# A change to a kernel

A Trainium2 kernel in raw Bass. Each change is traced through the code before it is run; then its result is given, and at the end why.

## The inputs

From the reference program:

~~~python
kernel_name = 'mk_seq_postln_d1_jaxref_r4_0c1eed'
~~~

The reference program's inputs, by name, type and shape:

~~~text
L0_attn_x: float32 [2, 2048, 256]
L0_attn_Wd: float32 [256, 256]
L0_attn_bd: float32 [256]
L0_attn_Wi: float32 [256, 256]
L0_attn_bi: float32 [256]
L0_attn_gamma: float32 [256]
L0_attn_beta: float32 [256]
L0_ffn_Wg: float32 [8, 256]
L0_ffn_routing_bias: float32 [8]
L0_ffn_W1: float32 [8, 682, 256]
L0_ffn_W2: float32 [8, 682, 256]
L0_ffn_W3: float32 [8, 256, 682]
L0_ffn_Ws1: float32 [682, 256]
L0_ffn_Ws2: float32 [682, 256]
L0_ffn_Ws3: float32 [256, 682]
~~~

## The kernel

This version passes the check below. Parts that the changes do not touch are left out, as marked.

~~~python
from contextlib import ExitStack
import numpy as np
import concourse.bass as bass
from concourse import mybir
P = 128
ALU = mybir.AluOpType
ACT = mybir.ActivationFunctionType
F32 = mybir.dt.float32
F16 = mybir.dt.float16
U32 = mybir.dt.uint32
AX_X = mybir.AxisListType.X
I32 = mybir.dt.int32
LN_EPS = 1e-5
TT = 512
JT = TT // P
TB = 256
JB = TB // P
XS = 16.0
WS = 64.0
def dims(H, D):
    full = H // P
    rem = H - full * P
    return full, rem, D // P
class Tally:
    def __init__(self, eng, sem, per_turn=0, turn=0):
        self.eng, self.sem, self.base, self.n = eng, sem, turn * per_turn, 0
    def add(self, ins):
        self.n += 1
        return ins.then_inc(self.sem, 1)
    def wait(self):
        self.eng.wait_ge(self.sem, self.base + self.n)
def build(nc, xT, x_tok, small, wpack, out):
    E1 = wpack.shape[0]
    E = E1 - 1
    K = 4
    N, D = x_tok.shape
    B = 2
    H = 682
    FC, REM, KD = dims(H, D)
    NC = FC + 1
    NT = N // P
# ... lines 42 to 44 left out
    NS = N // TB
    S1 = 9
    S2 = NS - S1
    NR = K * N // TB + E
    MW = KD * (2 * FC + 1) * P
# ... lines 50 to 56 stand in the diff
    BIG = 32768.0
    OG, OB, OR, OC, OGW = 0, D, 2 * D, 2 * D + E, 2 * D + E + 4
    OW = OGW + KD * E
    SM = OW + 2 * KD * D
    NG = K * N // P + E
    assert small.shape[1] == SM and KD == 2 and B == 2 and JB == 2 and NG * P < BIG
    assert HVS == 4 and NC == 6
    assert NT < FIELD and NR < FIELD and (NG + 1) * FIELD ** 2 < 1 << 24
    OWN = [[], [0, 1], [2], [3], [4], [], [5, 6]]
# ... lines 66 to 73 stand in the diff
            return ctx.enter_context(nc.sbuf_tensor(name, shape, dt))
        def sem(name):
            return ctx.enter_context(nc.semaphore(name))
        sm = sb("sm", [P, SM], F32)
# ... lines 78 to 86 stand in the diff
        def jd(n):
            return work[:, n, :].rearrange("p (j d) -> p j d", j=JT)
        xt, dec, inj, st, u, zr, yb = ([v(2 * n + b) for b in range(B)]
# ... lines 90 to 96 stand in the diff
        carry = sb("carry", [P, B, KD], F32)
        stat = sb("stat", [P, 8, 6], F32)
        mv1 = [sb(f"mv1{b}", [P, JT, 2], F32) for b in range(B)]
        mv2 = [sb(f"mv2{b}", [P, JT, 2], F32) for b in range(B)]
        ve = sb("ve", [P, JT], F32)
        rs1 = [sb(f"rs1{b}", [P, JT], F32) for b in range(B)]
        rs2 = [sb(f"rs2{b}", [P, JT], F32) for b in range(B)]
        gate = sb("gate", [P, NT, E], F32)
        top = sb("top", [P, NT, 8], F32)
        topi = sb("topi", [P, NT, 8], U32)
        topf = sb("topf", [P, NT, K], F32)
        ex = sb("ex", [P, NT, E], F32)
        es = sb("es", [P, NT], F32)
        iota_e = sb("iota_e", [P, E], F32)
        iota_r = sb("iota_r", [P, 1], F32)
        mask = sb("mask", [P, NT, E], F32)
        mask_h = sb("mask_h", [P, NT, E], F16)
        seg = sb("seg", [P, E, NT], F32)
# ... lines 115 to 121 stand in the diff
        cnt_i = sb("cnt_i", [P, 3, E], I32)
        pair_n = sb("pair_n", [P, E // 2], F32)
        blocks = sb("blocks", [P, E], I32)
        pairs = sb("pairs", [P, E // 2], I32)
# ... lines 126 to 129 left out
        wshared = sb("wshared", [P, 2 * (MW + DW)], F16)
# ... lines 131 to 133 left out
        wa, w3 = zip(*[weight_set(f) for f in
                       [work[:, w * SETW:(w + 1) * SETW, :].rearrange("p n f -> p (n f)").bitcast(F16)
                        for w in range(2)] + [wshared]])
        SH = 2
        xb = ([sb(f"xb{n}", [P, 2 * KD, TB], F16) for n in range(2)]
              + [sb(f"xb_odd{n}", [P, 2 * KD, TB], F16) for n in range(2)]
              + [sb(f"xb_half{n}", [P, 2 * KD, P], F16) for n in range(2)])
        sil = sb("sil", [P, SLOTS, TB], F32)
        g32 = sb("g32", [P, SLOTS, TB], F32)
# ... lines 143 to 151 stand in the diff
        na = sb("na", [P, 8], F32)
        nb = sb("nb", [P, 8], F32)
        psA = ctx.enter_context(nc.psum_tensor("psA", [P, 4, 512], F32))
        psB = ctx.enter_context(nc.psum_tensor("psB", [P, 2, 512], F32))
        psC = ctx.enter_context(nc.psum_tensor("psC", [P, 2, 512], F32))
# ... lines 157 to 159 left out
        xT_loaded = [sem(f"xT_loaded{b}") for b in range(B)]
        x_loaded = [sem(f"x_loaded{b}") for b in range(B)]
        weights_loaded = sem("weights_loaded")
        bases_written = sem("bases_written")
# ... lines 164 to 170 stand in the diff
        dve_steps = sem("dve_steps")
        states_ready = sem("states_ready")
        states_turned = sem("states_turned")
        states_read = sem("states_read")
# ... lines 175 to 191 left out
        exps_ready = sem("exps_ready")
        route_steps = sem("route_steps")
        mask_ready = sem("mask_ready")
        ranks_ready = sem("ranks_ready")
# ... lines 196 to 202 stand in the diff
        up_weights_ready = sem("up_weights_ready")
        xb_loaded = sem("xb_loaded")
        spare_filled = sem("spare_filled")
        up_ready = sem("up_ready")
        silu_ready = sem("silu_ready")
        gated_ready = sem("gated_ready")
        gated_high_ready = sem("gated_high_ready")
        gated_low_ready = sem("gated_low_ready")
        down_ready = sem("down_ready")
# ... lines 212 to 218 stand in the diff
        out_stored = sem("out_stored")
        block = ctx.enter_context(nc.Block())
        gamma = sm[:, OG:OG + D]
        beta = sm[:, OB:OB + D]
        rb = sm[:, OR:OR + E]
        bd = sm[:, OC:OC + 2]
        bi = sm[:, OC + 2:OC + 4]
        wg = sm[:, OGW:OGW + KD * E]
        wdi = sm[:, OW:OW + 2 * KD * D].rearrange("p (w k e) -> p w k e", w=2, k=KD)
        NCONST = 12
        steps = range(NSTEP)
        def tok(s):
            return (s % B) * (N // B) + s // B * TT
        def counted(eng, sem_, value):
# ... lines 233 to 239 stand in the diff
        def expert_row(eng, e):
            word = eng.value_load(blocks[0:1, bass.ds(e, 1)], min_val=1, max_val=(NG + 1) * FIELD ** 2 - 1)
            groups = eng.snap(word & (FIELD - 1), min_val=1, max_val=NT)
            first = eng.snap((word >> FIELD_BITS) & (FIELD - 1), min_val=0, max_val=NR)
            group = eng.snap(word >> (2 * FIELD_BITS), min_val=0, max_val=NG) if eng in moves_rows else None
            return eng.snap(groups >> 1), eng.snap(groups & 1), first, group
        def pair_rows(eng, p):
            if eng in moves_rows:
                return [expert_row(eng, 2 * p + w) for w in range(2)]
            word = eng.value_load(pairs[0:1, bass.ds(p, 1)], min_val=1, max_val=(NT + 1) * FIELD ** 2 - 1)
            first = eng.snap(word & (FIELD - 1), min_val=0, max_val=NR)
            n = [eng.snap((word >> FIELD_BITS) & (FIELD - 1), min_val=1, max_val=NT),
                 eng.snap(word >> (2 * FIELD_BITS), min_val=1, max_val=NT)]
            return [(eng.snap(n[0] >> 1), eng.snap(n[0] & 1), first, None),
                    (eng.snap(n[1] >> 1), eng.snap(n[1] & 1), eng.snap(first + ((n[0] + 1) >> 1)), None)]
        def early_slot(i):
            return (S1 - i) % 2
        def late_slot(i):
            return 2 if (i - S1) % 2 == 0 else 0
        def expert_blocks(eng, w, row, run):
            full, half, first, group = row
            double = eng.snap(full >> 1)
            odd = eng.snap(full & 1)
            def rows_from(n):
                return None if group is None else group + JB * n
            with eng.If(double > 0):
                with eng.Fori(0, double) as i:
                    for slot in range(2):
                        run(TB, first + (2 * i + slot), rows_from(2 * i + slot), slot)
            with eng.If(odd > 0):
                done = eng.snap(2 * double)
                run(TB, eng.snap(first + done), None if group is None else eng.snap(group + JB * done), 2 + w)
            with eng.If(half > 0):
                run(P, eng.snap(first + full), None if group is None else eng.snap(group + JB * full), 4 + w)
        def blocks_until(eng, e):
            full, half, first, _ = expert_row(eng, e)
            return eng.snap(eng.snap(first + full) + half)
        FINISH = [[S1 + q for q in OWN[i]] + list(range(sum(EXTRA[:i]), sum(EXTRA[:i + 1]))) for i in range(S2)]
        LOTS = [i for i in range(S2) if FINISH[i]]
        ORDER = []
        for i in range(S2):
            ORDER += [q for q in dict.fromkeys([S1 + i] + FINISH[i]) if q not in ORDER]
        assert sorted(ORDER) == list(range(NS))
        def experts(eng, run, first=None):
            with eng.Fori(0, E // 2) as p:
                pair = pair_rows(eng, p)
                for w in range(2):
                    if first:
                        first(2 * p + w)
                    expert_blocks(eng, w, pair[w], lambda T, b, group, slot: run(w, T, b, group, slot))
        @block.sync
        def _(sp):
            sp.dma_start(sm[:, OW:SM], small[:, OW:SM]).then_inc(wdi_loaded, 16)
# ... lines 293 to 314 stand in the diff
                sp.dma_start(xt[s % B], xT[:, :, tok(s):tok(s) + TT]).then_inc(xT_loaded[s % B], 16)
            def load_residual(s):
                if s >= B:
                    sp.wait_ge(first_normed, s - B + 1)
                sp.dma_start(u[s % B], x_tok[tok(s):tok(s) + TT, :].rearrange("(j p) d -> p j d", p=P))\
                    .then_inc(x_loaded[s % B], 16)
            load_turned(0)
            sp.dma_start(sm[:, 0:OW], small[:, 0:OW]).then_inc(small_loaded, 16)
# ... lines 323 to 335 left out
            sp.wait_ge(y_low_ready, NSTEP)
            for i in range(1, S1):
                load_shared(i, i, early_slot(i))
# ... lines 339 to 350 stand in the diff
                        sp.wait_ge(scattered[e][i], 16 * NT // 2)
                if e < 2:
                    sp.wait_ge(pads_written[e], 16 * (E - 1 if e else 1))
                expert_blocks(sp, e % 2, expert_row(sp, e), load_rows)
            r = blocks_until(sp, E - 1)
            for i in range(S1, NS):
                load_shared(r + i, i, late_slot(i))
        @block.gpsimd
        def _(pool):
# ... lines 360 to 363 left out
            pool.affine_select(out=ident[:, :], in_=ident[:, :], compare_op=ALU.not_equal, fill=1.0, base=0,
                               pattern=[[-1, P]], channel_multiplier=1).then_inc(consts_ready, 1)
            pool.affine_select(out=tri[:, :], in_=tri[:, :], compare_op=ALU.is_gt, fill=0.0, base=0,
                               pattern=[[1, P]], channel_multiplier=-1).then_inc(consts_ready, 1)
            pool.memset(seg[:, :, 0:1], 0.0).then_inc(consts_ready, 1)
            pool.memset(ones[:, :], 1.0).then_inc(consts_ready, 1)
            pool.memset(one8[:, :], 1.0).then_inc(consts_ready, 1)
            pool.memset(zeros[:, :], 0.0).then_inc(consts_ready, 1)
            pool.memset(neg_half[:, :], -0.5).then_inc(consts_ready, 1)
            pool.memset(carry[:, :, :], 0.0).then_inc(consts_ready, 1)
            pool.memset(g_hi[:, :, :], 0.0).then_inc(consts_ready, 1)
            pool.memset(w3[SH][:, 1, FC * D:DW], 0.0).then_inc(consts_ready, 1)
            pool.iota(iota_e[:, :], pattern=[[1, E]], base=0, channel_multiplier=0,
                      allow_small_or_imprecise_dtypes=True).then_inc(consts_ready, 1)
            pool.iota(iota_r[:, :], pattern=[[P, 1]], base=0, channel_multiplier=1,
                      allow_small_or_imprecise_dtypes=True).then_inc(consts_ready, 1)
            pool.sem_inc(down_read, 1)
            pool.sem_inc(gated_ready, HVS)
            pool.sem_inc(gated_low_ready, SLOTS)
            pool.sem_inc(rows_stored, 16)
            pool.wait_ge(small_loaded, 16)
            pool.wait_ge(consts_ready, NCONST)
            t = Tally(pool, pool_steps)
            def rstd(mv, rs, mv_sem, s, rs_sem):
                pool.wait_ge(mv_sem, s + 1)
                t.add(pool.tensor_scalar(ve[:, :], mv[:, :, 1], 1.0, LN_EPS, ALU.mult, ALU.add))
# ... lines 390 to 392 left out
                pool.sem_inc(rs_sem, 1)
            def residual(s):
                b = s % B
                pool.wait_ge(x_doubled, s + 1)
                pool.tensor_tensor(u[b], u[b], beta.unsqueeze(1).to_broadcast([P, JT, D]), ALU.add)\
                    .then_inc(residual_ready, 1)
            def low_rows(s):
# ... lines 400 to 403 left out
                pool.tensor_tensor(y_hl[:, g0:g0 + JT, 1, :], low_room[:, :, :], y_hl[:, g0:g0 + JT, 0, :],
# ... lines 405 to 424 left out
            for s in steps:
# ... lines 426 to 436 left out
                if 1 <= s <= len(pieces):
                    low_part(t, SH, *pieces[s - 1])
                    if s == 4:
                        t.wait()
                        pool.sem_inc(up_weights_ready, 1)
                    if s == len(pieces):
                        t.wait()
                        pool.sem_inc(weight_set_ready, 1)
                        fetch(1)
            low_rows(NSTEP - 1)
            def convert(n, w):
                pool.wait_ge(weights_loaded, 16 * n + 16)
                t = Tally(pool, convert_steps, 3 * len(pieces) + 1, n - 1)
# ... lines 450 to 455 left out
                pool.sem_inc(weight_set_ready, 1)
# ... lines 457 to 460 left out
            for w in range(2):
                last = pool.memset(w3[w][:, 1, FC * D:DW], 0.0)
            last.then_inc(consts_ready, 1)
            pool.wait_ge(consts_ready, NCONST + 1)
# ... lines 465 to 470 stand in the diff
                    if n > 1:
# ... lines 472 to 515 stand in the diff
                    counted(pool, down_ready, done + S1)
                    convert(e + 3, e % 2)
                    if e + 4 <= E:
                        fetch(e + 4)
                if e >= E - K:
                    counted(pool, rows_stored, done * 16 + 16)
                    combine(e - (E - K))
        @block.scalar
        def _(act):
# ... lines 525 to 536 left out
            def copies(s, rest=True):
# ... lines 538 to 540 left out
                act.activation(y_hl[:, g0:g0 + JT, 0, :], yb[b], ACT.Copy, scale=XS).then_inc(y_high_ready, 1)
                if s:
                    act.wait_ge(y_low_ready, s)
                act.activation(low_room[:, :, :], yb[b], ACT.Copy, scale=XS).then_inc(y_scaled, 1)
                act.wait_ge(yT_turned, s + 1)
                act.activation(yT, psC[:, :, :], ACT.Copy).then_inc(yT_ready, 1)
                if rest:
                    copy_y(s)
            def copy_y(s):
                g0 = tok(s) // P
                act.activation(y[:, g0:g0 + JT, :], yb[s % B], ACT.Copy).then_inc(y_copied, 1)
            def twice(s):
                act.wait_ge(x_loaded[s % B], 16 * (s // B) + 16)
                act.activation(u[s % B], u[s % B], ACT.Copy, scale=2.0).then_inc(x_doubled, 1)
# ... lines 555 to 565 left out
            def ffn_block(g, T=TB, ahead=None, beside=None):
                def silu(c):
# ... lines 568 to 570 left out
                    r0 = 0 if c < FC else R2
                    act.activation(sil[r0:r0 + n, c % SLOTS, 0:T], psA[0:n, c % HVS, 0:T], ACT.Silu,
                                   scale=1.0 / (XS * WS)).then_inc(silu_ready, 1)
                def high(c):
                    act.wait_ge(gated_ready, NC * g + c + 1 + HVS)
                    n = P if c < FC else REM
                    act.activation(g_hi[0:n, c, 0:T], g32[0:n, c % SLOTS, 0:T], ACT.Copy).then_inc(gated_high_ready, 1)
# ... lines 578 to 582 left out
                for c in range(first, NC):
# ... lines 584 to 586 left out
                        high(c - first)
                        silu(c)
                    else:
                        silu(c)
# ... lines 591 to 602 stand in the diff
                    .then_inc(rows_stored, 16)
            ffn_block(0, ahead=lambda: copies(NSTEP - 1, rest=False))
            copy_y(NSTEP - 1)
            ffn_block(1)
            act.wait_ge(shifted_ready, 1)
            act.activation(ex[:, :, :], ex[:, :, :], ACT.Exp).then_inc(exps_ready, 1)
            act.activation(nmv[:, 0, 0:2], bd, ACT.Silu).then_inc(table_loaded, 1)
            act.wait_ge(table_loaded, 1)
# ... lines 611 to 617 stand in the diff
                if part == 0:
                    act.wait_ge(lot_ready, lot + 1)
                groups = list(enumerate(q * JB + j for q in FINISH[LOTS[lot]] for j in range(JB)))
                for a, n in groups[part * len(groups) // parts:(part + 1) * len(groups) // parts]:
                    act.activation(y[:, n, :], y[:, n, :], ACT.Identity, scale=nr[:, a:a + 1], bias=nb[:, a:a + 1])\
                        .then_inc(groups_normed, 1)
            def store(lot):
                act.wait_ge(groups_normed, JB * sum(len(FINISH[i]) for i in LOTS[:lot + 1]))
                pairs = FINISH[LOTS[lot]]
                for run in [[q for q in pairs if q >= S1], [q for q in pairs if q < S1]]:
                    if run:
                        q, m = run[0], len(run)
                        act.dma_start(out[q * TB:(q + m) * TB, :].rearrange("(j p) d -> p j d", p=P),
                                      y[:, q * JB:(q + m) * JB, :]).then_inc(out_stored, 16)
                        stored[0] += 1
            for i in range(S2):
                lot = LOTS.index(i - 2) if i - 2 in LOTS else None
                ffn_block(r + S1 + i, beside=None if lot is None else lambda c: norm_groups(lot, c, NC - 1))
                if lot is not None:
                    store(lot)
            for lot in [n for n, i in enumerate(LOTS) if i >= S2 - 2]:
                norm_groups(lot, 0, 1)
                store(lot)
            act.wait_ge(out_stored, 16 * stored[0])
        @block.tensor
        def _(pe):
            pe.wait_ge(wdi_loaded, 16)
            def products(s, ms=range(KD)):
                b = s % B
                pe.wait_ge(xT_loaded[b], 16 * (s // B) + 16)
                for m in ms:
                    for w in range(2):
# ... lines 650 to 652 left out
                        for k in range(KD):
                            last = pe.matmul(psA[:, q, :], wdi[:, w, k, m * P:(m + 1) * P], xt[b][:, k, :],
                                             start=(k == 0), stop=(k == KD - 1))
                        last.then_inc(products_ready, 1)
            def states(s):
                b = s % B
                pe.wait_ge(states_ready, 2 * s + 2)
                for h in range(2):
                    if s:
                        pe.wait_ge(states_read, 2 * (s - 1) + h + 1)
                    for j in range(2):
                        for m in range(KD):
                            t0 = (2 * h + j) * P
                            last = pe.transpose(psB[:, h, j * D + m * P:j * D + (m + 1) * P],
                                                st[b][:, m, t0:t0 + P], ident[:, :])
                    last.then_inc(states_turned, 1)
            def y_turned(s):
# ... lines 670 to 673 left out
                for k in range(KD):
                    for j in range(JT):
                        last = pe.transpose(psC[:, k, j * P:(j + 1) * P], yb[b][:, j, k * P:(k + 1) * P], ident[:, :])
                last.then_inc(yT_turned, 1)
            def gates(s):
                pe.wait_ge(yT_ready, s + 1)
                for j in range(JT):
                    for k in range(KD):
                        last = pe.matmul(psC[:, 0, j * E:(j + 1) * E], yT[:, k, j * P:(j + 1) * P],
                                         wg[:, k * E:(k + 1) * E], start=(k == 0), stop=(k == KD - 1))
                last.then_inc(logits_summed, 1)
# ... lines 685 to 689 left out
            def up(w, g, chunks, T=TB, slot=0):
                W = wa[w][:, :, :].rearrange("p s (k c n) -> p s k c n", k=KD, n=P)
                def side(dst, ci):
                    for k in range(KD):
                        for n, (ws, xs_) in enumerate([(0, 0), (0, 1), (1, 0)]):
                            last = pe.matmul(dst, W[:, ws, k, ci, :], xb[slot][:, KD * xs_ + k, 0:T],
                                             start=(k == 0 and n == 0), stop=(k == KD - 1 and n == 2))
                    return last
                pe.wait_ge(xb_loaded, 32 * g + 32)
                for c in chunks:
                    before = c - 4 if c >= 4 else (c + 4 if c + 4 < NC else c) - NC
                    pe.wait_ge(gated_ready, NC * g + before + 1 + HVS)
                    last = side(psA[:, c % HVS, 0:T], 2 * c)
                    if c < FC:
                        last = side(psA[:, c % HVS, TB:TB + T], 2 * c + 1)
                    last.then_inc(up_ready, 1)
            def down(w, g, T=TB):
                W3 = w3[w][:, :, :].rearrange("p s (c d) -> p s c d", d=D)
                pe.wait_ge(down_read, g + 1)
                for c in range(NC):
                    pe.wait_ge(gated_low_ready, NC * g + c + 1 + SLOTS)
                    for j in range(T // P):
                        o = psB[:, j, 0:D]
                        if c < FC:
                            for n, (a, ws) in enumerate([(g_hi, 0), (g_hi, 1), (g_lo, 0)]):
                                pe.matmul(o, a[:, c, j * P:(j + 1) * P], W3[:, ws, c, :],
                                          start=(c == 0 and n == 0), stop=False)
                        else:
                            r = R2 + REM
                            for ws in range(2):
                                last = pe.matmul(o, g_hi[0:r, c, j * P:(j + 1) * P], W3[0:r, ws, c, :],
                                                 start=False, stop=(ws == 1))
                last.then_inc(down_ready, 1)
            def ffn_block(w, g, T=TB, slot=0):
                up(w, g, range(NC), T, slot)
                down(w, g, T)
# ... lines 726 to 728 left out
            pe.wait_ge(consts_ready, NCONST)
# ... lines 730 to 768 left out
        def _(dve):
            dve.wait_ge(small_loaded, 16)
            dve.wait_ge(consts_ready, NCONST)
            t = Tally(dve, dve_steps)
            def scan(s, m):
# ... lines 774 to 779 left out
                dve.tensor_tensor_scan(st[b][:, m, :], dec[b][:, m, :], inj[b][:, m, :], carry[:, b, m:m + 1],
                                       ALU.mult, ALU.add).then_inc(states_ready, 1)
# ... lines 782 to 828 left out
            def logits(s):
                g0 = tok(s) // P
                dve.wait_ge(logits_summed, s + 1)
                dve.tensor_tensor(gate[:, g0:g0 + JT, :], psC[:, 0, 0:JT * E].rearrange("p (t e) -> p t e", e=E),
                                  rb.unsqueeze(1).to_broadcast([P, JT, E]), ALU.add).then_inc(logits_ready, 1)
            def te(ap):
                return ap.unsqueeze(1).to_broadcast([P, NT, E])
            ngroup, nfull, nblock, upto, b_upto, start, limit, tail = (cnt[:, n, :] for n in range(8))
            flat = "p e t -> p (e t)"
            def largest():
                dve.wait_ge(logits_ready, NSTEP)
                for n in range(NT):
                    ins = dve.max(top[:, n, :], gate[:, n, :])
                t.add(ins)
                t.wait()
                dve.tensor_tensor(ex[:, :, :], gate[:, :, :], top[:, :, 0:1].to_broadcast([P, NT, E]), ALU.subtract)\
                    .then_inc(shifted_ready, 1)
            def choose():
                for n in range(NT):
                    ins = dve.max_index(topi[:, n, :], top[:, n, :], gate[:, n, :])
                t.add(ins)
                t.wait()
                t.add(dve.tensor_copy(topf[:, :, :], topi[:, :, 0:K]))
                t.wait()
                tek = hot.rearrange("p (t e k) -> p t e k", e=E, k=K)
                t.add(dve.tensor_tensor(tek, te(iota_e[:, :]).unsqueeze(3).to_broadcast([P, NT, E, K]),
                                        topf[:, :, :].unsqueeze(2).to_broadcast([P, NT, E, K]), ALU.is_equal))
                t.wait()
                t.add(dve.reduce_sum(mask[:, :, :], tek, axis=AX_X))
                t.wait()
                dve.tensor_copy(mask_h[:, :, :], mask[:, :, :]).then_inc(mask_ready, 1)
            def count():
                dve.wait_ge(exps_ready, 1)
                t.add(dve.tensor_tensor(ex[:, :, :], ex[:, :, :], mask[:, :, :], ALU.mult))
                t.wait()
# ... lines 864 to 869 stand in the diff
                t.add(dve.tensor_tensor_scan(inc[:, :, :].rearrange(flat), seg[:, :, :].rearrange(flat),
                                             tot[:, :, :].rearrange(flat), 0.0, ALU.mult, ALU.add))
                t.wait()
                t.add(dve.tensor_scalar(cnt_i[:, 0, :], inc[:, :, NT - 1], 1.0, P - 1.0, ALU.mult, ALU.add))
# ... lines 874 to 879 left out
                t.add(dve.tensor_tensor_scan(upto, one8[:, :], ngroup, 0.0, ALU.mult, ALU.add))
# ... lines 881 to 889 left out
                t.add(dve.tensor_tensor_scan(b_upto, one8[:, :], nblock, 0.0, ALU.mult, ALU.add))
# ... lines 891 to 894 left out
                t.add(dve.scalar_tensor_tensor(pair_n[:, :], both[:, :, 1], float(FIELD), both[:, :, 0],
                                               ALU.mult, ALU.add))
                t.add(dve.scalar_tensor_tensor(nblock, start, float(FIELD), b_upto, ALU.mult, ALU.add))
                t.wait()
                t.add(dve.scalar_tensor_tensor(pairs[:, :], pair_n[:, :], float(FIELD),
                                               b_upto.rearrange("p (q w) -> p q w", w=2)[:, :, 0],
                                               ALU.mult, ALU.add))
                t.wait()
                dve.scalar_tensor_tensor(blocks[:, :], nblock, float(FIELD), ngroup, ALU.mult, ALU.add)\
                    .then_inc(blocks_ready, 1)
            def places():
                t.add(dve.tensor_tensor(inc[:, :, :], inc[:, :, :], tot[:, :, :], ALU.subtract))
                t.add(dve.scalar_tensor_tensor(tail, start, float(P), cnt_i[:, 0, :], ALU.mult, ALU.add))
                t.wait()
                t.add(dve.scalar_tensor_tensor(inc[:, :, :], start.unsqueeze(2).to_broadcast([P, E, NT]), float(P),
                                               inc[:, :, :], ALU.mult, ALU.add))
                t.wait()
                t.add(dve.tensor_tensor(key[:, :, :], psC[:, 1, 0:NT * E].rearrange("p (t e) -> p t e", e=E),
                                        inc[:, :, :].rearrange("p e t -> p t e"), ALU.add))
                t.wait()
                t.add(dve.tensor_scalar(key[:, :, :], key[:, :, :], -1.0, BIG, ALU.mult, ALU.add))
                t.wait()
                t.add(dve.tensor_tensor(key[:, :, :], key[:, :, :], mask[:, :, :], ALU.mult))
                t.wait()
                for n in range(NT):
                    ins = dve.max(top[:, n, :], key[:, n, :])
                t.add(ins)
# ... lines 922 to 928 stand in the diff
                t.add(dve.tensor_scalar(pad[:, :], pad[:, :], 1.0 - P, None, ALU.add))
                t.wait()
                t.add(dve.tensor_tensor(pad2[:, :], pad[:, :], limit, ALU.is_ge))
# ... lines 932 to 947 stand in the diff
                    dve.wait_ge(silu_ready, NC * g + c + 1)
                    r0, n = (0, P) if c < FC else (R2, REM)
                    src = psA[:, c % HVS, TB:TB + T] if c < FC else psA[R2:R2 + REM, c % HVS, 0:T]
                    dve.scalar_tensor_tensor(g32[0:n, c % SLOTS, 0:T], src, 1.0 / (XS * WS),
                                             sil[r0:r0 + n, c % SLOTS, 0:T], ALU.mult, ALU.mult).then_inc(gated_ready, 1)
                def low(c):
                    dve.wait_ge(gated_high_ready, NC * g + c + 1)
                    if c < FC:
                        dst, n = g_lo[:, c, 0:T], P
                    else:
                        dst, n = g_hi[R2:R2 + REM, c, 0:T], REM
                    dve.tensor_tensor(dst, g32[0:n, c % SLOTS, 0:T], g_hi[0:n, c, 0:T], ALU.subtract)\
# ... lines 960 to 965 left out
            def add_shared(g, i):
                dve.wait_ge(down_ready, g + 1)
                for j in range(JB):
                    n = i * JB + j
                    ins = dve.scalar_tensor_tensor(one(y, n), psB[:, j, 0:D], 1.0 / WS, one(y, n), ALU.mult, ALU.add)
                ins.then_inc(down_read, 1)
            t = Tally(dve, dve_steps)
# ... lines 973 to 979 left out
                if s:
                    logits(s - 1)
            ffn_block(0)
# ... lines 983 to 989 stand in the diff
            for g in range(6, S1):
                ffn_block(g)
                add_shared(g, g)
            dve.wait_ge(blocks_ready, 1)
            experts(dve, lambda w, T, b, group, slot: ffn_block(b + S1, T))
            r = blocks_until(dve, E - 1)
            t = Tally(dve, norm_steps)
            def finish(lot, pairs):
                groups = [y[:, q * JB + j, :] for q in pairs for j in range(JB)]
                m = len(groups)
                if lot:
                    dve.wait_ge(groups_normed, JB * sum(len(FINISH[i]) for i in LOTS[:lot]))
# ... lines 1002 to 1014 left out
                t.add(dve.tensor_scalar(r_.bitcast(I32), a.bitcast(I32), -1.0, float(0x5f3759df), ALU.mult, ALU.add))
                for _ in range(3):
                    t.wait()
                    t.add(dve.tensor_tensor(a, r_, r_, ALU.mult))
                    t.wait()
                    t.add(dve.scalar_tensor_tensor(a, a, -0.5, v, ALU.mult, ALU.mult))
                    t.wait()
# ... lines 1022 to 1037 stand in the diff
def pack(a):
    x = np.asarray(a["L0_attn_x"])
    B, T, D = x.shape
    x_tok = np.ascontiguousarray(x.reshape(B * T, D))
    xT = np.ascontiguousarray(x_tok.T.reshape(D // P, P, B * T).transpose(1, 0, 2))
    def cols(v):
        return np.asarray(v).reshape(D // P, P).T
    def rows(m):
        m = np.asarray(m)
        return m.reshape(D // P, P, -1).transpose(1, 0, 2).reshape(P, -1)
    small = np.concatenate(
        [np.broadcast_to(np.asarray(a[f"L0_attn_{n}"])[None], (P, D)) for n in ("gamma", "beta")]
        + [np.broadcast_to(np.asarray(a["L0_ffn_routing_bias"])[None], (P, a["L0_ffn_routing_bias"].shape[0]))]
        + [cols(a["L0_attn_bd"]), cols(a["L0_attn_bi"]), rows(np.asarray(a["L0_ffn_Wg"]).T)]
        + [rows(a["L0_attn_Wd"]), rows(a["L0_attn_Wi"])], axis=1)
# ... lines 1053 to 1056 left out
    FC, REM, KD = dims(H, D)
    up = np.zeros((E1, P, KD, 2 * FC + 1, P), W1.dtype)
    for n, w in enumerate((W1, W2)):
# ... lines 1060 to 1062 left out
    down = np.zeros((E1, P, FC + 1, D), W3.dtype)
    w3t = W3.transpose(0, 2, 1)
    down[:, :, :FC] = w3t[:, :FC * P].reshape(E1, FC, P, D).transpose(0, 2, 1, 3)
    for n in range(2):
        down[:, n * 64:n * 64 + REM, FC] = w3t[:, FC * P:]
    wpack = np.concatenate([up.reshape(E1, P, -1), down.reshape(E1, P, -1)], axis=2)
# ... lines 1069 to 1080 left out
~~~

## The check

Each version is built for the chip and then run in the instruction-level simulator with its race detector on. The run must end, and the outputs must be finite and agree with the reference within bounds. A version can fail by a data race, a semaphore race, a deadlock, NaN or inf, wrong values, a read of memory that it has not written, or a refusal by the build. The simulator fills memory that was never written with NaN and refuses most reads of bytes that still belong to an earlier tile.

## Change 1, to the kernel above

~~~diff
--- before.py
+++ after.py
@@ -50,7 +50,7 @@
     DW = NC * D
     HVS = 4
     SLOTS = 3
-    GS = 4
+    GS = 2
     FIELD_BITS = 7
     FIELD = 1 << FIELD_BITS
     R2 = 64
@@ -66,8 +66,10 @@
     EXTRA = [0, 2, 2, 3, 2, 0, 0]
     assert OWN[-1]
     assert len(EXTRA) == S2 and sum(EXTRA) == S1 and sorted(sum(OWN, [])) == list(range(S2))
-    eo = nc.dram_tensor("rows_by_place", [NG * P, D], F32, kind="Internal").ap()
-    xs = eo.bitcast(F16)
+    RW = 2 * D + 2 * E
+    xs = nc.dram_tensor("rows_by_place", [NG * P, RW], F16, kind="Internal").ap()
+    xs_weights = xs[:, 2 * D:RW].bitcast(F32)
+    eo = nc.dram_tensor("results_by_place", [NG * P, D], F32, kind="Internal").ap()
     ctx = ExitStack()
     with ctx:
         def sb(name, shape, dt):
@@ -78,9 +80,11 @@
         ident = sb("ident", [P, P], F32)
         tri = sb("tri", [P, P], F16)
         ones = sb("ones", [P, P], F16)
-        zeros = sb("zeros", [P, D], F32)
+        zeros = sb("zeros", [P, RW], F16)
         y = sb("y", [P, NT, D], F32)
-        y_hl = sb("y_hl", [P, NT, 2, D], F16)
+        y_rows = sb("y_rows", [P, NT, RW], F16)
+        y_hl = y_rows[:, :, 0:2 * D].rearrange("p n (s d) -> p n s d", s=2)
+        y_weights = y_rows[:, :, 2 * D:RW].bitcast(F32)
         work = sb("work", [P, 15, KD * TT], F32)
         def kt(n):
             return work[:, n, :].rearrange("p (k t) -> p k t", k=KD)
@@ -90,7 +94,6 @@
                                        for n, v in enumerate((kt, kt, kt, kt, jd, jd, jd)))
         yT = kt(14)
         hot = work[:, 10, :]
-        hot2 = work[:, 11, :]
         SETW = (MW + DW) // (KD * TT) + 1
         assert 2 * SETW <= 10
         neg_half = sb("neg_half", [P, JT], F32)
@@ -115,7 +118,6 @@
         tot = sb("tot", [P, E, NT], F32)
         inc = sb("inc", [P, E, NT], F32)
         key = sb("key", [P, NT, E], F32)
-        wk = sb("wk", [P, NT, K], F32)
         place = sb("place", [P, K, NT], U32)
         one8 = sb("one8", [P, E], F32)
         cnt = sb("cnt", [P, 8, E], F32)
@@ -143,9 +145,10 @@
         g_hi = sb("g_hi", [P, NC, TB], F16)
         g_lo = sb("g_lo", [P, FC, TB], F16)
         eb = sb("eb", [P, JB, D], F32)
-        back = sb("back", [P, GS, D], F32)
-        low_room = back
-        assert GS == JT
+        low_room = sb("low_room", [P, JT, D], F32)
+        row_weights = ([sb(f"row_weights{n}", [P, JB, E], F32) for n in range(2)]
+                       + [sb(f"row_weights_odd{n}", [P, JB, E], F32) for n in range(2)]
+                       + [sb(f"row_weights_half{n}", [P, 1, E], F32) for n in range(2)])
         nmv = sb("nmv", [P, 8, 2], F32)
         nv = sb("nv", [P, 8], F32)
         nr = sb("nr", [P, 8], F32)
@@ -164,7 +167,6 @@
         consts_ready = sem("consts_ready")
         pool_steps = sem("pool_steps")
         convert_steps = sem("convert_steps")
-        scale_steps = sem("scale_steps")
         products_ready = sem("products_ready")
         products_read = sem("products_read")
         table_loaded = sem("table_loaded")
@@ -196,7 +198,7 @@
         blocks_ready = sem("blocks_ready")
         places_ready = sem("places_ready")
         pad_places_ready = sem("pad_places_ready")
-        row_weights_ready = sem("row_weights_ready")
+        payload_ready = sem("payload_ready")
         scattered = [[sem(f"scattered{k}_{i}") for i in range(2)] for k in range(K)]
         pads_written = [sem(f"pads_written{n}") for n in range(2)]
         weight_set_ready = sem("weight_set_ready")
@@ -212,7 +214,6 @@
         down_read = sem("down_read")
         rows_stored = sem("rows_stored")
         rows_gathered = [sem(f"rows_gathered{q}") for q in range(GS)]
-        rows_added = sem("rows_added")
         lot_ready = sem("lot_ready")
         norm_steps = sem("norm_steps")
         groups_normed = sem("groups_normed")
@@ -233,7 +234,7 @@
             eng.wait_ge(sem_, value)
             eng.sem_inc(passed, 1)
         def one_row(ap, t):
-            return ap[:, bass.ds(t, 1), :, :].rearrange("p a s d -> p (a s d)")
+            return ap[:, bass.ds(t, 1), 0:2 * D].rearrange("p a d -> p (a d)")
         def one(ap, t):
             return ap[:, bass.ds(t, 1), :].rearrange("p a d -> p (a d)")
         moves_rows = (nc.sync, nc.scalar)
@@ -293,22 +294,23 @@
             spare = K * N
             def fill_spare():
                 sp.wait_ge(consts_ready, NCONST)
-                sp.dma_start(eo[spare:NG * P, :].rearrange("(n p) d -> p n d", p=P),
-                             zeros[:, :].unsqueeze(1).to_broadcast([P, NG - spare // P, D])).then_inc(spare_filled, 16)
+                sp.dma_start(xs[spare:NG * P, :].rearrange("(n p) d -> p n d", p=P),
+                             zeros[:, :].unsqueeze(1).to_broadcast([P, NG - spare // P, RW])).then_inc(spare_filled, 16)
             def room_for(b):
                 if not isinstance(b, int):
-                    counted(sp, xb_loaded, 32 * b)
+                    counted(sp, xb_loaded, 48 * b)
                     counted(sp, up_ready, NC * (b - 1))
                     return
                 if b > 0:
-                    sp.wait_ge(xb_loaded, 32 * b)
+                    sp.wait_ge(xb_loaded, 48 * b)
                 if b > 1:
                     sp.wait_ge(up_ready, NC * (b - 1))
             def load_shared(b, i, slot):
                 room_for(b)
                 for j in range(JB):
                     sp.dma_start_transpose(out=xb[slot][:, :, j * P:(j + 1) * P],
-                                           in_=one_row(y_hl, JB * i + j)).then_inc(xb_loaded, 16)
+                                           in_=one_row(y_rows, JB * i + j)).then_inc(xb_loaded, 16)
+                sp.sem_inc(xb_loaded, 16)
             def load_turned(s):
                 if s >= B:
                     sp.wait_ge(products_ready, 4 * (s - B) + 4)
@@ -339,12 +341,17 @@
             sp.wait_ge(blocks_ready, 1)
             def load_rows(T, b, group, slot):
                 room_for(S1 + b)
-                for j in range(T // P):
+                J = T // P
+                for j in range(J):
                     r0 = nc.s_assert_within(sp.snap((group + j) * P), 0, (NG - 1) * P)
-                    sp.dma_start_transpose(out=xb[slot][:, :, j * P:(j + 1) * P], in_=xs[bass.ds(r0, P), :])\
+                    sp.dma_start_transpose(out=xb[slot][:, :, j * P:(j + 1) * P], in_=xs[bass.ds(r0, P), 0:2 * D])\
                         .then_inc(xb_loaded, 16)
-                if T < TB:
+                if J < JB:
                     sp.sem_inc(xb_loaded, 16)
+                counted(sp, down_read, S1 + b)
+                r0 = nc.s_assert_within(sp.snap(group * P), 0, (NG - J) * P)
+                sp.dma_start(row_weights[slot][:, :, :],
+                             xs_weights[bass.ds(r0, T), :].rearrange("(j p) e -> p j e", p=P)).then_inc(xb_loaded, 16)
             for e in range(E):
                 if e < K:
                     for i in range(2):
@@ -465,6 +472,7 @@
             convert(1, 0)
             fetch(2)
             pool.wait_ge(places_ready, 1)
+            pool.wait_ge(payload_ready, 1)
             pool.wait_ge(spare_filled, 16)
             for k in range(K):
                 for n in range(NT):
@@ -472,44 +480,36 @@
                         pool.wait_ge(scattered[k][n % 2], 16 * (n // 2))
                     pool.indirect_dma_start(
                         out=xs, out_offset=bass.IndirectOffsetOnAxis(ap=place[:, k, n:n + 1], axis=0),
-                        in_=y_hl[:, n, :, :].rearrange("p s d -> p (s d)"), in_offset=None).then_inc(scattered[k][n % 2], 16)
+                        in_=y_rows[:, n, :], in_offset=None).then_inc(scattered[k][n % 2], 16)
                 if k < 2:
                     if k == 0:
                         pool.wait_ge(pad_places_ready, 1)
                     for e in ([0], range(1, E))[k]:
                         pool.indirect_dma_start(
                             out=xs, out_offset=bass.IndirectOffsetOnAxis(ap=pad_at[:, e:e + 1], axis=0),
-                            in_=zeros[:, :].bitcast(F16), in_offset=None, bounds_check=NG * P - 1, oob_is_err=False)\
+                            in_=zeros[:, :], in_offset=None, bounds_check=NG * P - 1, oob_is_err=False)\
                             .then_inc(pads_written[k], 16)
                 if k == 1:
                     convert(2, 1)
                     fetch(3)
             pool.wait_ge(blocks_ready, 1)
-            t3 = Tally(pool, scale_steps)
             turn = [0]
             def gather(k, n):
-                q = turn[0] % GS
-                if turn[0] >= GS:
-                    pool.wait_ge(rows_added, turn[0] - GS + 1)
+                m = turn[0]
+                q = m % GS
+                if m >= GS:
+                    pool.wait_ge(rows_gathered[q], 16 * (m // GS))
                 pool.indirect_dma_start(
-                    out=back[:, q, :], out_offset=None, in_=eo,
-                    in_offset=bass.IndirectOffsetOnAxis(ap=place[:, k, n:n + 1], axis=0)).then_inc(rows_gathered[q], 16)
+                    out=y[:, n, :], out_offset=None, in_=eo,
+                    in_offset=bass.IndirectOffsetOnAxis(ap=place[:, k, n:n + 1], axis=0), compute_op=ALU.add)\
+                    .then_inc(rows_gathered[q], 16)
                 turn[0] += 1
-            def add_rows(k, n, m):
-                q = m % GS
-                pool.wait_ge(rows_gathered[q], 16 * (m // GS + 1))
-                t3.add(pool.tensor_scalar(back[:, q, :], back[:, q, :], wk[:, n, k:k + 1], 1.0, ALU.mult, ALU.mult))
-                t3.wait()
-                pool.tensor_tensor(y[:, n, :], y[:, n, :], back[:, q, :], ALU.add).then_inc(rows_added, 1)
             def combine(k):
-                order = list(range(NT)) if k < K - 1 else [n for q in ORDER for n in range(q * JB, (q + 1) * JB)]
-                for a, n in enumerate(order):
+                if k == 0:
+                    pool.wait_ge(down_read, S1 + 1)
+                order = range(NT) if k < K - 1 else [n for q in ORDER for n in range(q * JB, (q + 1) * JB)]
+                for n in order:
                     gather(k, n)
-                    if a >= GS - 1:
-                        add_rows(k, order[a - GS + 1], turn[0] - GS)
-                for a in range(NT - GS + 1, NT):
-                    add_rows(k, order[a], turn[0] - NT + a)
-            pool.wait_ge(row_weights_ready, 1)
             for e in range(E):
                 done = blocks_until(pool, e)
                 if e + 2 < E:
@@ -591,12 +591,16 @@
                         high(c - first)
                 for c in range(NC - first, NC):
                     high(c)
-            def expert_rows(w, T, b, group, slot):
+            def expert_rows(e, T, b, group, slot):
                 ffn_block(b + S1, T)
+                act.wait_ge(xb_loaded, 48 * (b + S1) + 48)
                 act.wait_ge(down_ready, b + S1 + 1)
                 act.wait_ge(rows_stored, 16 * b + 16)
                 J = T // P
-                act.activation(eb[:, 0:J, :], psB[:, 0:J, 0:D], ACT.Copy).then_inc(down_read, 1)
+                for j in range(J):
+                    last = act.activation(eb[:, j, :], psB[:, j, 0:D], ACT.Copy,
+                                          scale=row_weights[slot][:, j, e:e + 1])
+                last.then_inc(down_read, 1)
                 act.wait_ge(down_read, b + S1 + 2)
                 r0 = nc.s_assert_within(act.snap(group * P), 0, (NG - J) * P)
                 act.dma_start(eo[bass.ds(r0, T), :].rearrange("(j p) d -> p j d", p=P), eb[:, 0:J, :])\
@@ -611,7 +615,9 @@
             for g in range(2, S1):
                 ffn_block(g)
             act.wait_ge(blocks_ready, 1)
-            experts(act, expert_rows)
+            for e in range(E):
+                expert_blocks(act, e % 2, expert_row(act, e),
+                              lambda T, b, group, slot: expert_rows(e, T, b, group, slot))
             r = blocks_until(act, E - 1)
             stored = [0]
             def norm_groups(lot, part, parts):
@@ -864,6 +870,10 @@
                 t.add(dve.reduce_sum(es[:, :], ex[:, :, :], axis=AX_X))
                 t.wait()
                 t.add(dve.reciprocal(es[:, :], es[:, :]))
+                t.wait()
+                dve.scalar_tensor_tensor(y_weights, ex[:, :, :], 1.0 / WS,
+                                         es[:, :].unsqueeze(2).to_broadcast([P, NT, E]), ALU.mult, ALU.mult)\
+                    .then_inc(payload_ready, 1)
                 dve.wait_ge(ranks_ready, 1)
                 t.add(dve.tensor_copy(tot[:, :, :], psC[:, 1, NT * E:2 * NT * E].rearrange("p (t e) -> p e t", e=E)))
                 t.wait()
@@ -922,7 +932,7 @@
                 t.wait()
                 dve.tensor_scalar(place[:, :, :], top[:, :, 0:K].rearrange("p t k -> p k t"), -1.0, BIG,
                                   ALU.mult, ALU.add).then_inc(places_ready, 1)
-            def weights():
+            def pads():
                 t.add(dve.tensor_scalar(limit, upto, float(P), None, ALU.mult))
                 t.add(dve.tensor_tensor(pad[:, :], tail, iota_r[:, :].to_broadcast([P, E]), ALU.add))
                 t.wait()
@@ -932,16 +942,6 @@
                 t.wait()
                 dve.scalar_tensor_tensor(pad_at[:, :], pad2[:, :], BIG, pad[:, :], ALU.mult, ALU.add)\
                     .then_inc(pad_places_ready, 1)
-                t.add(dve.scalar_tensor_tensor(ex[:, :, :], ex[:, :, :], 1.0 / WS,
-                                               es[:, :].unsqueeze(2).to_broadcast([P, NT, E]), ALU.mult, ALU.mult))
-                tke = hot.rearrange("p (t k e) -> p t k e", e=E, k=K)
-                tke2 = hot2.rearrange("p (t k e) -> p t k e", e=E, k=K)
-                t.add(dve.tensor_tensor(tke, key[:, :, :].unsqueeze(2).to_broadcast([P, NT, K, E]),
-                                        top[:, :, 0:K].unsqueeze(3).to_broadcast([P, NT, K, E]), ALU.is_equal))
-                t.wait()
-                t.add(dve.tensor_tensor(tke2, tke, ex[:, :, :].unsqueeze(2).to_broadcast([P, NT, K, E]), ALU.mult))
-                t.wait()
-                dve.reduce_sum(wk[:, :, :], tke2, axis=AX_X).then_inc(row_weights_ready, 1)
             def ffn_block(g, T=TB):
                 def gated(c):
                     dve.wait_ge(gated_low_ready, NC * g + c + 1)
@@ -983,7 +983,7 @@
             logits(NSTEP - 1)
             add_shared(0, 0)
             t = Tally(dve, route_steps)
-            for g, part in enumerate((largest, choose, count, places, weights), start=1):
+            for g, part in enumerate((largest, choose, count, places, pads), start=1):
                 part()
                 ffn_block(g)
                 add_shared(g, g)
@@ -1022,16 +1022,18 @@
                     t.add(dve.scalar_tensor_tensor(r_, a, 1.5, r_, ALU.add, ALU.mult))
                 t.wait()
                 dve.scalar_tensor_tensor(nb[:, 0:m], mean, -1.0, r_, ALU.mult, ALU.mult).then_inc(lot_ready, 1)
-            summed = (K - 1) * NT
+            def gathered(q):
+                for m in range((K - 1) * NT + JB * q, (K - 1) * NT + JB * (q + 1)):
+                    dve.wait_ge(rows_gathered[m % GS], 16 * (m // GS + 1))
             for i in range(S2):
                 g = r + S1 + i
                 ffn_block(g)
                 if i - 1 in LOTS:
                     lot = FINISH[i - 1]
-                    dve.wait_ge(rows_added, summed + JB * (max(ORDER.index(q) for q in lot) + 1))
+                    gathered(max(ORDER.index(q) for q in lot))
                     counted(dve, down_read, g + 1)
                     finish(LOTS.index(i - 1), lot)
-                dve.wait_ge(rows_added, summed + JB * (ORDER.index(S1 + i) + 1))
+                gathered(ORDER.index(S1 + i))
                 add_shared(g, S1 + i)
             counted(dve, down_read, g + 2)
             finish(len(LOTS) - 1, FINISH[S2 - 1])
~~~

### Trace

1. The hunks, in order.
 - GS goes from 4 to 2.
 - `rows_by_place` becomes F16 rows of width RW = 2D+2E, with `xs_weights` an F32 view of the tail. `eo` becomes its own DRAM tensor.
 - `zeros` is widened to RW in F16. `y_rows` holds `y_hl` and `y_weights`. `hot2` and `wk` go.
 - `low_room` gets its own buffer, and six `row_weights` buffers appear.
 - Semaphores `scale_steps`, `row_weights_ready` and `rows_added` go. `payload_ready` arrives.
 - `one_row` slices 0:2D.
 - `fill_spare` writes `xs`.
 - `room_for` counts 48 per block on `xb_loaded`. `load_shared` adds `sp.sem_inc(xb_loaded, 16)`. `load_rows` adds a row-weight DMA of 16.
 - Pool scatters whole `y_rows` rows, then gathers straight into `y` with an add.
 - Act scales by `row_weights[slot][:, j, e:e+1]` and waits at 48 per block. Its expert loop becomes a static one.
 - DVE writes `y_weights` in `count`. `weights` becomes `pads`. Waits on `rows_added` become waits on `rows_gathered`.

2. Payload writer. The `scalar_tensor_tensor(y_weights, ...)` on DVE reads `es` after `t.wait()` on the reciprocal, and it increments `payload_ready`. Pool has `pool.wait_ge(payload_ready, 1)` before the first scatter of `y_rows`. The F16 parts of `y_rows` come from Act's `y_hl` copies and from the pool's `low_rows`, under the same bytes. The F32 view starts at half-element 2D with RW even, so it is 4-byte aligned. This closes.

3. Spare and pad rows. `zeros` is memset under `consts_ready`, and `fill_spare` waits for that. Pool waits for `spare_filled` before scattering. Pad scatters use `zeros[:, :]` of RW halves, which matches a row of `xs`. This closes.

4. Do the gathers into `y` collide? Gather m waits `rows_gathered[q] >= 16*(m//2)`. For m = 0 and 1 there is no wait. For m = 2, q = 0, the wait is 16. With NT even, round k repeats group n at the same parity. The last order lists groups in pairs q*JB, q*JB+1, so a position's parity equals the group's. Hence every earlier add to y[:, n] is complete before the next is issued. The Trainium skill's DMA page requires such a semaphore wait between accumulates to the same bytes, and that wait is present. `combine(0)` waits `down_read >= S1+1`, which is after the early `add_shared` writes. The late ones wait in `gathered(...)` for positions 96+JB*q and the next (with NT = 32). Closed.

5. Reuse of `row_weights`. The load does `counted(sp, down_read, S1 + b)`. `down_read` starts at 1, so this value means block S1+b-2 has been read. Consecutive slots alternate 0,1, then 2+w, 4+w. An expert has at least one row group, so the same slot returns no sooner than two blocks later. Act's read of `row_weights[slot]` follows `act.wait_ge(xb_loaded, 48 * (b + S1) + 48)`, the full total. That use is closed.

6. Who else waits on `xb_loaded`? Increments per block are now:
 - shared: two transposes of 16 each plus a sequencer increment of 16, total 48;
 - expert full: two transposes plus the weights DMA, total 48;
 - expert half: one transpose, one sequencer increment and one weights DMA, total 48.
 SP's `room_for` uses 48*b and Act uses 48. The tensor engine's `up` has `pe.wait_ge(xb_loaded, 32 * g + 32)`, and no hunk touches it.

7. Is that wait still sufficient? By hand:
 - g = 0: it waits for 32 of 48. The three increments come from transpose j=0, transpose j=1 and `sp.sem_inc(xb_loaded, 16)`. The last does not wait for the transposes. So 32 may be transpose 0 plus the sequencer increment, or both transposes, or transpose 1 plus the sequencer increment.
 - g = 1: it waits for 64 = 48 + 16, so any one of block 1's three increments meets it, the sequencer one included.
 - g = 2: it waits for 96, exactly the totals of blocks 0 and 1. Nothing of block 2 is required.
 - g = 9 (first expert): 320, while blocks 0 to 5 alone give 288 and 0 to 6 give 336. The wait lies in block 6, long past.
 The last blocks are further behind.

8. Could another printed line order the tensor engine behind the loads? In `up` the next wait is on `gated_ready`, which is about `psA` slots. `down` waits `down_read` and `gated_low_ready`, which come after `up`. SP's `room_for(b)` holds the load behind `up_ready`, not the reverse. The tensor engine's main sequence is left out, yet `ffn_block(w, g, T, slot)` calls `up(w, g, ...)` with this wait. No printed line closes it.

9. Consequence in order. At g = 0 the 32 wait can be met by different sets of increments, and the third increment is unordered with the wait. The Trainium skill's DMA page warns of this arithmetic: a threshold that other completions can fill does not show that a given transfer has landed. In the passing code 32 needed both increments, and `sp.wait_ge(xb_loaded, 32 * b)` kept the next block's increments back. From g = 2 the read `xb[slot][:, KD * xs_ + k, 0:T]` has no order at all against the transposes that write it, which is a data race on SBUF.

10. The remaining places. `eb` is written after `rows_stored`. Act's DMA waits `down_read >= b+S1+2`, the increment of its last copy. The copies read PSUM behind `down_ready`. These hold.

11. Weighing. The fault is the stale `32 * g + 32` against 48 per block, and it does not hang, since the count only rises faster. The earliest place is the tensor engine's first wait, where two of three unordered increments meet 32. That is an ambiguous wait, ahead of the plain data race on `xb` at g = 2. The forecast is a semaphore race, with a data race as the close alternative.

Verdict before the run: it fails with a semaphore race (chance of passing: 4 in 100).

### Result

The version failed with a semaphore race.

~~~text
SemaphoreRace: PE (I-8471) waits for semaphore $156 xb_loaded >= 32, which can be met by SP (I-84) (incremented it to 16), SP (I-85) (incremented it to 32) and also by SP (I-85) (incremented it to 32), SP (I-86) (incremented it to 48): on hardware the wait may pass after either.
~~~

## Why change 1 failed

Another version passed the same check. Against the failing version (the hunks that bear on the fault; 10 others are left out):

~~~diff
--- before.py
+++ after.py
@@ -701,7 +702,7 @@
                             last = pe.matmul(dst, W[:, ws, k, ci, :], xb[slot][:, KD * xs_ + k, 0:T],
                                              start=(k == 0 and n == 0), stop=(k == KD - 1 and n == 2))
                     return last
-                pe.wait_ge(xb_loaded, 32 * g + 32)
+                pe.wait_ge(xb_loaded, 48 * g + 48)
                 for c in chunks:
                     before = c - 4 if c >= 4 else (c + 4 if c + 4 < NC else c) - NC
                     pe.wait_ge(gated_ready, NC * g + before + 1 + HVS)
~~~

Each block now raises `xb_loaded` by 48. A shared block gets two transposes of 16 and the new `sp.sem_inc(xb_loaded, 16)`; an expert block also totals 48 with its row-weight DMA. The tensor engine still waits `pe.wait_ge(xb_loaded, 32 * g + 32)`.

At g = 0 the wait is 32 of 48. Nothing makes `sp.sem_inc` wait for the transposes, so two different pairs of the three increments can meet 32. The message gives I-84 with I-85, or I-85 with I-86. I-84 and I-85 are likely the transposes and I-86 the plain increment.

For g = 1 the wait is 64 = 48 + 16, met by any one increment of block 1. From g = 2 it is 96 = 2 × 48, so block 2's load is not required at all (not run).

The message supplies the deciding rule, that a wait must not be reachable by different increments. The DMA page agrees: only the full count shows that data has landed.

The repair's `48 * g + 48` needs every increment of block g, and SP's `48 * b` holds back the next block's. It cures the fault. In the kernel before the change, 32 was the full total.

A chip would be harmed: `up` could read `xb[slot]` before its transposes land.

The trace in hindsight. Step 6 decided it, by totalling 48 per block and finding `32 * g + 32` untouched by any hunk; step 7's numbers recount correctly: 64 = 48 + 16, 96 = 2 × 48, and 320 between 288 and 336.

The result settles the choice left open in step 11: the g = 0 wait was reported before any race on `xb`. That second fault, the unordered read from g = 2, was not run; the passing version lacks it, since `48 * g + 48` orders the read.

Step 8 rested on the printed `up`, with the tensor engine's main sequence left out. Step 2 named the `y_hl` writers without tracing a wait between them and the scatter.

To carry over. When a change adds an increment per block to a shared semaphore, recompute every wait on that semaphore on every engine, including functions outside the diff, and check that each threshold equals the full total of its block where the block's increments are unordered among themselves, and that every increment it does not count is ordered after the wait or after the increments it counts.
